# A change to a kernel

A Trainium2 kernel in raw Bass. Each change is traced through the code before it is run; then its result is given, and at the end why.

## The inputs

From the reference program:

~~~python
kernel_name = 'mk_gps_d2_gnn_r8_052da7'
~~~

The reference program's inputs, by name, type and shape:

~~~text
x: float32 [6250, 256]
src: int32 [200000]
dst: int32 [200000]
edge_type_8: int32 [200000]
L0_gnn_Wp: float32 [256, 256]
L0_gnn_a_src: float32 [1, 8, 32]
L0_gnn_a_trg: float32 [1, 8, 32]
L0_gnn_Wskip: float32 [256, 256]
L0_gnn_bias: float32 [256]
L0_mix_Wq: float32 [256, 256]
L0_mix_Wk: float32 [256, 256]
L0_mix_Wv: float32 [256, 256]
L0_mix_Wm: float32 [256, 256]
L0_mix_W1: float32 [512, 512]
L0_mix_W2: float32 [512, 256]
L0_mix_g1: float32 [256]
L0_mix_b1: float32 [256]
L0_mix_g2: float32 [256]
L0_mix_b2: float32 [256]
L0_ffn_W_fx: float32 [256, 512]
L0_ffn_b_fx: float32 [512]
L0_ffn_W_x: float32 [256, 512]
L0_ffn_b_x: float32 [512]
L0_ffn_W_slice: float32 [64, 64]
L0_ffn_b_slice: float32 [64]
L0_ffn_W_q: float32 [64, 64]
L0_ffn_W_k: float32 [64, 64]
L0_ffn_W_v: float32 [64, 64]
L0_ffn_W_out: float32 [512, 256]
L0_ffn_b_out: float32 [256]
L0_ffn_temperature: float32 [1, 8, 1, 1]
L1_gnn_weight: float32 [8, 256, 256]
L1_gnn_bias: float32 [256]
L1_mix_Wqkv: float32 [768, 256]
L1_mix_bqkv: float32 [768]
L1_mix_Wproj: float32 [256, 256]
L1_mix_bproj: float32 [256]
L1_mix_temperature: float32 [1, 8, 1, 1]
L1_ffn_gate_w: float32 [256, 8]
L1_ffn_gate_b: float32 [8]
L1_ffn_W1: float32 [8, 256, 512]
L1_ffn_b1: float32 [8, 512]
L1_ffn_W2: float32 [8, 512, 256]
L1_ffn_b2: float32 [8, 256]
~~~

## The kernel

This version passes the check below. Parts that the changes do not touch are left out, as marked.

~~~python
import struct
from contextlib import ExitStack
import concourse.bass as bass
from concourse import mybir
ALU = mybir.AluOpType
ACT = mybir.ActivationFunctionType
AX = mybir.AxisListType
F32 = mybir.dt.float32
BF16 = mybir.dt.bfloat16
I32 = mybir.dt.int32
I16 = mybir.dt.int16
RMAX = bass.bass_isa.ReduceOp.max
N, C, E = 6250, 256, 200000
P = 125
NT = N // P
H, D = 8, 32
EC = E // P
LANES = 128
# ... lines 19 to 24 left out
LN_EPS = 1e-5
NEG = -1e30
R = 8
# ... lines 28 to 53 left out
    sb = m.sb
    m.ident = sb("ident", [128, 128], F32)
    m.ones = sb("ones", [128, 128], F32)
    m.count_p = sb("count_p", [128, P], F32)
# ... lines 58 to 61 left out
        def _(pool):
            pool.memset(m.ident[:, :], 0.0).then_inc(m.s_const, 1)
            pool.memset(m.ones[:, :], 1.0).then_inc(m.s_const, 1)
            pool.memset(m.ones3[:, :], 1.0)
            pool.iota(m.count_p[:, :], [[1, P]], base=0, channel_multiplier=0,
                      allow_small_or_imprecise_dtypes=True)
            pool.wait_ge(m.s_const, 2)
            pool.affine_select(out=m.ident[:, :], in_=m.ident[:, :], compare_op=ALU.not_equal, fill=1.0,
                               base=0, pattern=[[-1, 128]], channel_multiplier=1)
# ... lines 71 to 83 left out
def row_sums(dve, m, n):
    dve.bn_stats(m.tmp[:, 6 * n:6 * n + 6], m.x[:, n, :])
def row_statistics(nc, m, mean, rstd, tmp, name):
    six = tmp[:, 0:NT * 6].rearrange("p (t s) -> p t s", s=6)
    d = tmp[:, NT * 6:NT * 7]
    v = tmp[:, NT * 7:NT * 8]
    s_var, s_std = m.sem(f"s_var_{name}"), m.sem(f"s_std_{name}")
# ... lines 91 to 105 left out
        def _(act):
            act.wait_ge(s_var, 1)
            act.activation(v, v, ACT.Sqrt).then_inc(s_std, 1)
# ... lines 109 to 111 left out
FS = 2048
# ... lines 113 to 133 left out
        def _(pool):
            pool.iota(p_i[:, :], [[0, 1]], base=0, channel_multiplier=1).then_inc(s_iota, 1)
            pool.iota(m.spare_no[:, :, :], [[0, NT], [128, 2]], base=0, channel_multiplier=1).then_inc(s_iota, 1)
            pool.iota(m.spare_node[:, :, :], [[128, NT], [0, 2]], base=NOBODY, channel_multiplier=0).then_inc(s_iota, 1)
# ... lines 138 to 155 left out
def sorts_and_rows(nc, m, a, row_i, node_f):
    with ExitStack() as ctx:
        sb, ps, sem = m.scope(nc, ctx)
        bits = lambda x: x.bitcast(I32)
        Q = FS // 4
# ... lines 161 to 167 left out
        s_fill, s_node_t, s_src = sem("se_s_fill"), sem("se_s_node_t"), sem("se_s_src")
# ... lines 169 to 172 left out
        p_t, p_a, p_b, p_kv = (ps(f"rowbank{k}", [128, 512]) for k in range(4))
# ... lines 174 to 176 left out
        s_xn, s_tr, s_xt, s_mb, s_ma, s_kmin, s_kexp, s_sc, s_kv, s_mkv, s_act, s_blocks = (sem("pr_" + x) for x in (
            "s_xn", "s_tr", "s_xt", "s_mb", "s_ma", "s_kmin", "s_kexp", "s_sc", "s_kv", "s_mkv", "s_act", "s_blocks"))
        s_out = [sem(f"pr_s_out{u}") for u in range(2)]
        s_q, s_min, s_exp, s_qf, s_num, s_mn, s_tm, s_mt, s_o, s_var, s_std, s_norm, s_xm, s_tz, s_zt, s_h, s_relu, s_y = (
            sem("mi_" + x) for x in ("s_q", "s_min", "s_exp", "s_qf", "s_num", "s_mn", "s_tm", "s_mt", "s_o", "s_var",
                                     "s_std", "s_norm", "s_xm", "s_tz", "s_zt", "s_h", "s_relu", "s_y"))
# ... lines 183 to 189 left out
        pb = lambda name, shape, dt: prep.enter_context(nc.sbuf_tensor(name, shape, dt))
# ... lines 191 to 198 left out
        spare = pb("spare", [128, NT, 2], I32)
        prep.close()
        early = ExitStack()
        eb = lambda name, shape: early.enter_context(nc.sbuf_tensor(name, shape, F32))
        prod = eb("prod", [128, 2, 2, C])
        xn = [eb(f"xn{u}", [P, C]) for u in range(2)]
        row = [eb(f"row{u}", [P, TW]) for u in range(2)]
# ... lines 206 to 226 left out
        six, ysix = sb("mi_six", [P, 2, 6], F32), sb("mi_ysix", [P, 2, 6], F32)
# ... lines 228 to 247 left out
        with m.block() as block:
            @block.sync
            def _(sp):
                def sort_work():
# ... lines 252 to 267 left out
                    for k in range(2 * COUNTED):
# ... lines 269 to 276 stand in the diff
                        yield
                def row_work():
                    sp.wait_ge(s_zero, 3)
                    sp.dma_start(m.table0[N:N + 1, :], pad_row[:, :]).then_inc(s_pad, 16)
# ... lines 281 to 289 left out
                    for n in range(NT):
# ... lines 291 to 293 left out
                        sp.dma_start(m.table0[n * P:n * P + P, :], row[n % 2][:, :]).then_inc(s_out[n % 2], 16)
# ... lines 295 to 301 left out
                weave(plan, sort=sort_work(), rows=row_work())
# ... lines 303 to 309 stand in the diff
                    dve.memset(pick[:, :, :], 0.0)
# ... lines 311 to 883 left out
        self.at = -1
# ... lines 885 to 909 left out
            def _(sp):
                all_of(sp, self.parts["sync"])
            @block.scalar
            def _(act):
                all_of(act, self.parts["scalar"])
            @block.vector
            def _(dve):
                all_of(dve, self.parts["vector"])
            @block.tensor
            def _(pe):
                all_of(pe, self.parts["tensor"])
# ... lines 921 to 932 left out
        sb, ps, sem = m.scope(nc, ctx)
# ... lines 934 to 967 left out
            def _(pool):
                pool.wait_ge(s_top, 1)
                pool.partition_all_reduce(top[:, :], top[:, :], P, RMAX).then_inc(s_all, 1)
# ... lines 971 to 977 left out
        sb, ps, sem = m.scope(nc, ctx)
# ... lines 979 to 985 left out
        diff = sb("at_diff", [128, G, H], F32)
# ... lines 987 to 1164 left out
        sb, ps, sem = m.scope(nc, ctx)
# ... lines 1166 to 1179 left out
            def _(pool):
                pool.wait_ge(s_top, 1)
                pool.partition_all_reduce(top[:, :], top[:, :], 128, RMAX).then_inc(s_all, 1)
            @block.scalar
            def _(act):
                act.wait_ge(s_gap, 1)
                act.activation(z[:, :, :], z[:, :, :], ACT.Exp, scale=-1.0).then_inc(s_exp, 1)
def attention_add(nc, m, a, acc, z):
    with ExitStack() as ctx:
        sb, ps, sem = m.scope(nc, ctx)
# ... lines 1190 to 1196 left out
            def _(sp):
                for n in range(NT):
                    if n >= 4:
                        sp.wait_ge(s_sum, n - 3)
                    sp.dma_start(skip[n % 4][:, :], m.skip_rows[n * P:n * P + P, :]).then_inc(s_skip[n % 4], 16)
            @block.scalar
            def _(act):
                for n in range(NT):
                    act.wait_ge(s_low, n + 1)
                    act.activation(low[n % 2][:, :], low[n % 2][:, :], ACT.Exp).then_inc(s_exp, 1)
# ... lines 1207 to 1235 left out
        sb, ps, sem = m.scope(nc, ctx)
# ... lines 1237 to 1246 left out
        p_t = [ps(f"sw_p_t{k}", [128, 512]) for k in range(2)]
        p_w = [ps(f"sw_p_w{k}", [128, 512]) for k in range(2)]
        p_b = ps("sw_p_b", [128, 512])
        s_zero, s_w, s_t, s_xt, s_p = (sem("sw_" + x) for x in ("s_zero", "s_w", "s_t", "s_xt", "s_p"))
        with m.block() as block:
            @block.sync
            def _(sp):
                sp.dma_start(w_x[:, :, :], a["L0_ffn_W_x"].rearrange("(c p) n -> p c n", p=128)).then_inc(s_w, 16)
                sp.dma_start(b_x1[:, :], a["L0_ffn_b_x"].rearrange("(o p) -> p o", p=128), allow_slow_non_contiguous=True).then_inc(s_w, 16)
                sp.dma_start(b_s[:, :], a["L0_ffn_b_slice"].rearrange("(o p) -> o p", o=1).broadcast_to((3, SL))).then_inc(s_w, 16)
                sp.dma_start(temp[:, :], a["L0_ffn_temperature"].rearrange("a h b c -> a (h b c)").broadcast_to((128, H))).then_inc(s_w, 16)
                sp.wait_ge(s_zero, 1)
                for k in range(2):
                    sp.dma_start(two[64 * k:64 * k + 64, 64 * k:64 * k + 64], a["L0_ffn_W_slice"]).then_inc(s_w, 16)
# ... lines 1261 to 1299 left out
def slice_weights(nc, m, w_log, b_log, swt, sx):
    with ExitStack() as ctx:
        sb, ps, sem = m.scope(nc, ctx)
        xn = [sb(f"sl_xn{u}", [P, C + 1], F32) for u in range(3)]
        xt = [sb(f"sl_xt{u}", [128, 2, P], F32) for u in range(2)]
# ... lines 1305 to 1309 left out
        p_t, p_w = ps("sl_p_t", [128, 512]), ps("sl_p_w", [128, 512])
        s_xn, s_tr, s_xt, s_log, s_sub, s_exp, s_sw, s_wt, s_swt, s_sum = (sem("sl_" + x) for x in (
# ... lines 1312 to 1318 stand in the diff
                def norm(n):
                    if n >= 3:
                        act.wait_ge(s_sum, n - 2)
                    act.activation(xn[n % 3][:, 0:C], m.x[:, n, :], ACT.Identity, scale=m.rstd[:, n:n + 1],
                                   bias=m.nmr[:, n:n + 1]).then_inc(s_xn, 1)
                def copy_xt(n):
                    act.wait_ge(s_tr, n + 1)
                    if n >= 2:
                        act.wait_ge(s_log, n - 1)
                    act.copy(xt[n % 2][:, :, :].rearrange("p c n -> p (c n)"), p_t[:, 0:2 * P]).then_inc(s_xt, 1)
# ... lines 1329 to 1379 left out
                def logits(n):
                    pe.wait_ge(s_xt, n + 1)
                    if n >= 2:
                        pe.wait_ge(s_sub, n - 1)
                    for c in range(2):
                        pe.matmul(p_l[n % 2][0:P, :], xt[n % 2][:, c, :], w_log[:, c, :], start=c == 0, stop=False)
                    pe.matmul(p_l[n % 2][0:P, :], m.ones3[:, 0:P], b_log[:, :], start=False, stop=True).then_inc(s_log, 1)
# ... lines 1387 to 1406 left out
        sb, ps, sem = m.scope(nc, ctx)
# ... lines 1408 to 1417 left out
        b_fx, norm = v[0:1, :], kt[0:1, :]
# ... lines 1419 to 1424 left out
            def _(sp):
                sp.dma_start(w_fx[:, :, :], a["L0_ffn_W_fx"].rearrange("(c p) n -> p c n", p=128)).then_inc(s_w, 16)
                sp.dma_start(b_fx[:, :], a["L0_ffn_b_fx"].rearrange("(o n) -> o n", o=1)).then_inc(s_w, 16)
                for k, w in enumerate((a["L0_ffn_W_q"], a["L0_ffn_W_k"], a["L0_ffn_W_v"])):
                    sp.dma_start(w_qkv[:, k, :], w).then_inc(s_w, 16)
                sp.wait_ge(s_pe, 2)
                sp.dma_start(w_out[:, :, :], a["L0_ffn_W_out"].rearrange("(h c) n -> c h n", c=64)).then_inc(s_w_out, 16)
# ... lines 1432 to 1522 left out
            def _(act):
                act.wait_ge(s_exp, 1)
                act.activation(att[:, :], att[:, :], ACT.Exp, scale=DS ** -0.5).then_inc(s_exp, 1)
def slice_add(nc, m, a, swt, w_back, table_w):
    with ExitStack() as ctx:
        sb, ps, sem = m.scope(nc, ctx)
        bias = sb("so_bias", [P, C], F32)
# ... lines 1530 to 1533 left out
            def _(sp):
                sp.dma_start(bias[:, :], a["L0_ffn_b_out"].rearrange("(o c) -> o c", o=1).broadcast_to((P, C))).then_inc(s_b, 16)
                for c in range(2):
                    sp.dma_start(table_w[:, c, :, :], a["L1_gnn_weight"][:, 128 * c:128 * c + 128, :].rearrange("r p o -> p r o")).then_inc(m.s_table_w, 16)
            @block.tensor
            def _(pe):
                for n in range(NT):
                    if n >= 4:
                        pe.wait_ge(s_x, n - 3)
                    for o in range(4):
                        mm = pe.matmul(p_o[n % 4][0:P, 0:C], swt[:, n, o, :], w_back[:, o, :], start=o == 0, stop=o == 3)
                    mm.then_inc(s_o, 1)
# ... lines 1546 to 1568 left out
def relation_table(nc, m, w, row_i, node_f):
    with ExitStack() as ctx:
        sb, ps, sem = m.scope(nc, ctx)
        bits = lambda x: x.bitcast(I32)
        Q = FS // 4
        xn = [sb(f"rt_xn{u}", [P, C], F32) for u in range(2)]
        xt = [sb(f"rt_xt{u}", [128, 2, P], F32) for u in range(2)]
        row = [sb(f"rt_row{u}", [P, R, C], F32) for u in range(2)]
        keys = [sb(f"rt_keys{u}", [128, FS], F32) for u in range(2)]
        turned = sb("rt_turned", [128, FS], F32)
        p_t = [ps(f"rt_p_t{u}", [128, 512]) for u in range(2)]
        p_w = [ps(f"rt_p_w{k}", [128, 512]) for k in range(4)]
        p_k = [ps(f"rt_p_k{k}", [128, 512]) for k in range(2)]
        s_xn, s_tr, s_xt, s_mm, s_bank = (sem("rt_" + x) for x in (
            "s_xn", "s_tr", "s_xt", "s_mm", "s_bank"))
# ... lines 1584 to 1588 left out
            def _(sp):
                sp.dma_start(keys[0][:, :], m.src_keys).then_inc(s_keys, 16)
                for n in range(NT):
                    sp.wait_ge(s_bank, 4 * n + 4)
                    sp.dma_start(m.table1.rearrange("(n r) c -> n r c", r=R)[n * P:n * P + P, :, :],
                                 row[n % 2][:, :, :]).then_inc(s_out[n % 2], 16)
                for u in range(2):
                    sp.wait_ge(s_out[u], NT // 2 * 16)
            @block.scalar
            def _(act):
                def norm(n):
                    if n >= 2:
                        act.wait_ge(s_tr, n - 1)
                    act.activation(xn[n % 2][:, :], m.x[:, n, :], ACT.Identity, scale=m.rstd[:, n:n + 1],
                                   bias=m.nmr[:, n:n + 1]).then_inc(s_xn, 1)
# ... lines 1604 to 1757 left out
QUAD_AT = 52
NC = H + 1
def relational_plan():
    pairs, early = CH // 2, 11 * (QUAD_AT + 1) // 2
# ... lines 1762 to 1775 left out
def relational_mix(nc, m, a, row_i, node_f, acc):
    with ExitStack() as ctx:
        sb, ps, sem = m.scope(nc, ctx)
# ... lines 1779 to 1781 left out
        s_hot, s_agg, s_acc, s_edge_b = (sem("ag_" + x) for x in ("s_hot", "s_agg", "s_acc", "s_edge_b"))
# ... lines 1783 to 1786 left out
        xn = sb("mo_xn", [P, C], F32)
        xt = sb("mo_xt", [128, 2, P], F32)
        sq = xn
        root = [sb(f"mo_root{u}", [P, H], F32) for u in range(2)]
# ... lines 1791 to 1795 left out
        m_far = sb("m_far", [128, 2, 2, HALF], F32)
# ... lines 1797 to 1803 stand in the diff
        b_term = prod[1][0:3, 4, :, :].rearrange("p s i -> p (s i)").bitcast(BF16)
# ... lines 1805 to 1811 left out
        p_t, p_k, p_v, p_q = p_f[:, 0:2 * P], p_f[0:P, 0:C], p_f[0:P, C:2 * C], p_f[0:P, C:2 * C]
# ... lines 1813 to 1816 left out
        p_y = p_n[2:4]
# ... lines 1818 to 1820 left out
        s_xn, s_tr, s_xt, s_kv, s_sq, s_sum, s_root, s_v, s_k, s_prod, s_fold = (sem("mo_" + x) for x in (
            "s_xn", "s_tr", "s_xt", "s_kv", "s_sq", "s_sum", "s_root", "s_v", "s_k", "s_prod", "s_fold"))
        r_xn, r_tr, r_xt, r_q, r_sq, r_sum, r_root, r_qn, r_prod, r_turn, r_part, r_mul, r_y, r_yn, r_ty, r_yt, r_o, r_x = (
            sem("qa_" + x) for x in ("s_xn", "s_tr", "s_xt", "s_q", "s_sq", "s_sum", "s_root", "s_qn", "s_prod", "s_turn",
                                     "s_part", "s_mul", "s_y", "s_yn", "s_ty", "s_yt", "s_o", "s_x"))
        plan, bank, free = relational_plan()
        with nc.Block() as block:
            @block.gpsimd
            def _(pool):
                for i in range(CH // 2):
                    if i >= RING:
                        pool.wait_ge(s_agg, i - RING + 1)
                    for j in range(2):
                        pool.indirect_dma_start(out=rows[:, i % RING, j, :], out_offset=None, in_=m.table1,
                                                in_offset=bass.IndirectOffsetOnAxis(ap=row_i[:, 2 * i + j:2 * i + j + 1], axis=0)
# ... lines 1836 to 1842 stand in the diff
                    sp.dma_start(b_in[:, lo:lo + wide.shape[1]], wide.broadcast_to((3, wide.shape[1]))).then_inc(s_w, 16)
# ... lines 1844 to 1912 left out
            def _(dve):
# ... lines 1914 to 1936 left out
                def row_work():
                    for f in MIX_FRAMES:
                        k, i, q = f + 1, f - QUAD_AT + 1, f - QUAD_AT + 2
                        e = f - QUAD_AT - 1
                        for t in range(SLOTS):
# ... lines 1942 to 2013 left out
                            if 0 <= q < NT and t == 16:
                                dve.wait_ge(r_sq, q + 1)
                                dve.tensor_reduce(root[0][:, :], heads(sq[:, :]), AX.X, ALU.add).then_inc(r_sum, 1)
                            yield
                def one_hot(n):
                    dve.tensor_tensor(hot[n % 2][:, :, :], m.count_p[:, :].unsqueeze(1).broadcast_to((128, HOTS, P)),
                                      node_f[:, n * HOTS:n * HOTS + HOTS].unsqueeze(2).broadcast_to((128, HOTS, P)),
                                      ALU.is_equal).then_inc(s_hot, 1)
                def edge_work():
                    for i in range(CH // 2):
                        for j in range(2):
                            n, g = divmod(2 * i + j, G)
                            if g == 0:
                                tiles = ahead if n > 0 else tiles_of(nc, mybir.EngineType.DVE, m.tile_src, 0)
# ... lines 2028 to 2034 stand in the diff
# ... lines 2035 to 2041 left out
# ... lines 2042 to 2048 stand in the diff
# ... lines 2049 to 2051 left out
            def _(pe):
# ... lines 2053 to 2189 left out
                pe.wait_ge(s_zero, 1)
# ... lines 2191 to 2218 stand in the diff
        w2 = sb("ex_w2", [128, NE, 4, C], F32)
# ... lines 2220 to 2226 stand in the diff
        hid = [space[:, HID_AT + 2 * u:HID_AT + 2 * u + 2, :].rearrange("p h c -> p (h c)") for u in range(2)]
        back = space[:, BACK_AT:BACK_AT + 2 * RING_G, :].rearrange("p (r k) c -> p r k c", k=2)
        xt = [sb(f"ex_xt{u}", [128, 2, 2 * P], F32) for u in range(2)]
        prob = sb("ex_prob", [P, NT, NE], F32)
# ... lines 2231 to 2244 stand in the diff
        place = sb("ex_place", [128, 2, NT], I32)
# ... lines 2246 to 2267 stand in the diff
        pairs = NT // 2
        def experts_of(engine, g):
            return nc.values_load_multi_w_load_instructions(
                chunk_e[0:1, MG * g:MG * g + MG], engines=[engine], min_val=0, max_val=NE - 1,
                skip_runtime_bounds_check_because="the number of an expert is a count from 0, made at most NE - 1")[1]
        with m.block() as block:
            @block.sync
            def _(sp):
                sp.dma_start(w_g[:, :, :], a["L1_ffn_gate_w"].rearrange("(c p) e -> p c e", p=128)).then_inc(s_g, 16)
                sp.dma_start(b_g[:, :], a["L1_ffn_gate_b"].rearrange("(o e) -> o e", o=1).broadcast_to((P, NE))).then_inc(s_g, 16)
# ... lines 2278 to 2280 left out
                    sp.dma_start(w2[:, :, k, :], a["L1_ffn_W2"][:, 128 * k:128 * k + 128, :].rearrange("e p n -> p e n")).then_inc(s_w, 16)
# ... lines 2282 to 2292 stand in the diff
                        sp.dma_start(m.moe_out[LANES * k:LANES * k + LANES, :], ys[:, k % RY, :]).then_inc(s_st[k % RY], 16)
# ... lines 2294 to 2299 left out
            def _(act):
# ... lines 2301 to 2317 stand in the diff
                        if c >= 1:
                            act.wait_ge(s_y, c)
                        act.copy(ht[(c + 1) % 2].rearrange("p q n -> p (q n)"), p_u[(c + 1) % 2][:, :]).then_inc(s_ht, 1)
# ... lines 2321 to 2324 left out
            def _(pool):
                pool.affine_select(out=before[:, :, :], in_=m.ones[0:P, 0:NE * NE].rearrange("p (e j) -> p e j", e=NE),
                                   compare_op=ALU.is_gt, fill=0.0, base=0, pattern=[[1, NE], [-1, NE]],
# ... lines 2328 to 2340 stand in the diff
                    r = n % RING_G
# ... lines 2342 to 2348 left out
            def _(dve):
# ... lines 2350 to 2358 left out
                def ranks(g):
# ... lines 2360 to 2372 left out
                    dve.tensor_tensor(same[:, :, :, :], same[:, :, :, :],
                                      before[:, :, :].unsqueeze(1).broadcast_to((P, GT, NE, NE)), ALU.mult)
                    dve.drain()
# ... lines 2376 to 2415 stand in the diff
                for s, k in enumerate((1, 2, 4)):
                    dve.tensor_tensor(num[(s + 1) % 2][:, k:NE], num[s % 2][:, k:NE], num[s % 2][:, 0:NE - k], ALU.add)
# ... lines 2418 to 2441 stand in the diff
                dve.drain()
# ... lines 2443 to 2446 left out
                def copy_turned(c):
                    dve.wait_ge(s_tc, c + 1)
                    if c >= 2:
                        dve.wait_ge(s_h, c - 1)
                    dve.tensor_copy(xtc[c % 2][:, :, :].rearrange("p c n -> p (c n)"), p_t[c % 2][:, 0:2 * LANES]).then_inc(s_xtc, 1)
# ... lines 2452 to 2482 left out
            def _(pe):
                pe.wait_ge(s_g, 32)
                def gate(i):
                    pe.wait_ge(s_xt, i + 1)
# ... lines 2487 to 2489 left out
                    for j in range(2):
                        at = NE * (2 * (i % 5) + j)
                        for c in range(2):
# ... lines 2493 to 2498 stand in the diff
                        pe.wait_ge(s_xt, i - 1)
                    for c in range(2):
                        for j in range(2):
# ... lines 2502 to 2514 stand in the diff
                        pe.wait_ge(s_xtc, c - 1)
# ... lines 2516 to 2535 left out
                def back_to_rows(c, e):
# ... lines 2537 to 2539 left out
                    for q in range(4):
                        mm = pe.matmul(p_y[c % 2][:, 0:C], ht[c % 2][:, q, :],
# ... lines 2542 to 2548 stand in the diff
                        k = c + 2
                        if k % MG == 0:
# ... lines 2551 to 2558 left out
def program(nc, a, out):
    with ExitStack() as ctx:
        m = Shared()
        m.sb = lambda name, shape, dt: ctx.enter_context(nc.sbuf_tensor(name, shape, dt))
        m.sem = lambda name: ctx.enter_context(nc.semaphore(name))
        m.block = nc.Block
# ... lines 2565 to 2578 left out
        def scope(nc, inner):
            return (lambda name, shape, dt: inner.enter_context(nc.sbuf_tensor(name, shape, dt)),
                    lambda name, shape: inner.enter_context(nc.psum_tensor(name, shape, F32)),
                    phase_semaphore)
        m.scope = scope
        m.table0 = nc.dram_tensor("table0", (N + 1, TW), F32).ap()
# ... lines 2585 to 2591 stand in the diff
        m.mean = m.sb("mean", [P, NT], F32)
        m.rstd = m.sb("rstd", [P, NT], F32)
        m.nmr = m.sb("nmr", [P, NT], F32)
        m.tmp = m.sb("tmp", [P, NT * 8], F32)
# ... lines 2596 to 2598 left out
        early = lambda name, shape, dt: sorted_edges.enter_context(nc.sbuf_tensor(name, shape, dt))
# ... lines 2600 to 2619 left out
        with ExitStack() as relational:
# ... lines 2621 to 2625 left out
            with ExitStack() as tables:
                table_w = tables.enter_context(nc.sbuf_tensor("table_w", [128, 2, R, C], F32))
                with ExitStack() as slices:
# ... lines 2629 to 2643 left out
                    shift_of(nc, m, m.mean, m.rstd, m.nmr)
                relation_table(nc, m, table_w, row_src, node_src)
# ... lines 2646 to 2657 stand in the diff
        def _(dve):
            dve.scalar_tensor_tensor(out=nmr[:, :], in0=mean[:, :], scalar=-1.0, in1=rstd[:, :],
                                     op0=ALU.mult, op1=ALU.mult)
# ... lines 2661 to 2684 left out
~~~

## The check

Each version is built for the chip and then run in the instruction-level simulator with its race detector on. The run must end, and the outputs must be finite and agree with the reference within bounds. A version can fail by a data race, a semaphore race, a deadlock, NaN or inf, wrong values, a read of memory that it has not written, or a refusal by the build. The simulator fills memory that was never written with NaN and refuses most reads of bytes that still belong to an earlier tile.

## Change 1, to the kernel above

~~~diff
--- before.py
+++ after.py
@@ -269,8 +269,6 @@
                         yield
                     sp.wait_ge(s_src, 1)
                     sp.dma_start(m.src_keys, keys[0][:, :]).then_inc(s_kept, 16)
-                    sp.dma_start(m.moe_in[0:MC * LANES, :].rearrange("(p a) (h c) -> p (a h) c", p=LANES, h=2),
-                                 m.ones[:, :].unsqueeze(1).broadcast_to((128, 2 * MC, 128))).then_inc(s_fill, 16)
                     sp.dma_start(m.moe_out[MC * LANES:, :].rearrange("(p a) (h c) -> p (a h) c", p=LANES, h=2),
                                  m.ones[:, :].unsqueeze(1).broadcast_to((128, 6, 128))).then_inc(s_fill, 16)
                     for k in range(SORTED):
@@ -303,7 +301,7 @@
                 sp.wait_ge(s_node_t, 1)
                 sp.dma_start(m.node_t.rearrange("(p e) -> p e", p=128), keys[0][:, FS // 2:FS].bitcast(BF16)).then_inc(s_fill, 16)
                 sp.wait_ge(s_kept, 16)
-                sp.wait_ge(s_fill, 48)
+                sp.wait_ge(s_fill, 32)
             @block.vector
             def _(dve):
                 def sort_work():
@@ -1312,7 +1310,14 @@
             "s_xn", "s_tr", "s_xt", "s_log", "s_sub", "s_exp", "s_sw", "s_wt", "s_swt", "s_sum"))
         zero = sb("sl_zero", [128, C + 1], F32)
         s_zero = sem("sl_s_zero")
+        s_fill = sem("sl_s_fill")
         with m.block() as block:
+            @block.sync
+            def _(sp):
+                for e in range(NE):
+                    sp.dma_start(m.moe_in[CAP * e:CAP * e + CAP, :].rearrange("(p a) (h c) -> p (a h) c", p=LANES, h=2),
+                                 m.ones[:, :].unsqueeze(1).broadcast_to((128, 2 * CAP // LANES, 128))).then_inc(s_fill, 16)
+                sp.wait_ge(s_fill, 16 * NE)
             @block.scalar
             def _(act):
                 act.wait_ge(s_zero, 1)
@@ -1797,7 +1802,8 @@
         v_sum = sb("v_sum", [3, 2, HALF], BF16)
         part = [sb(f"qa_part{k}", [128, 4, P], F32) for k in range(2)]
         z = sb("qa_z", [P, H], F32)
-        y = sb("qa_y", [P, C], F32)
+        y_all = sb("qa_y", [128, C], F32)
+        y = y_all[0:P, :]
         yt = sb("qa_yt", [128, 2, P], F32)
         zero = prod[0][:, 0, :, :].rearrange("p s i -> p (s i)")
         b_in, b_rest = (prod[1][0:3, k:k + 2, :, :].rearrange("p h s i -> p (h s i)") for k in (0, 2))
@@ -1836,7 +1842,7 @@
                                                 ).then_inc(s_gath[i % RING], 16)
             @block.sync
             def _(sp):
-                sp.dma_start(y[:, :], a["L1_gnn_bias"].rearrange("(o c) -> o c", o=1).broadcast_to((P, C))).then_inc(s_edge_b, 16)
+                sp.dma_start(y_all[:, :], a["L1_gnn_bias"].rearrange("(o c) -> o c", o=1).broadcast_to((128, C))).then_inc(s_edge_b, 16)
                 sp.dma_start(w[:, :, :], a["L1_mix_Wqkv"][:, C:3 * C].rearrange("(c p) n -> p c n", p=128)).then_inc(s_w, 16)
                 for lo, bias in ((0, a["L1_mix_bqkv"][C:3 * C]), (2 * C, a["L1_mix_bqkv"][0:C]), (3 * C, a["L1_mix_bproj"])):
                     wide = bias.rearrange("(o n) -> o n", o=1)
@@ -2028,7 +2034,7 @@
                             if 2 * i + j > 0:
                                 dve.wait_ge(s_acc, 2 * i + j)
                             dve.wait_ge(s_agg, i + 1)
-                            row = acc[:, bass.ds(tiles[g], 1), :].rearrange("p o w -> p (o w)")
+                            row = acc[0:P, bass.ds(tiles[g], 1), :].rearrange("p o w -> p (o w)")
                             dve.tensor_tensor(row, row, p_edge[bank[i]][0:P, C * j:C * j + C], ALU.add).then_inc(s_acc, 1)
                             if g == G - 2 and n + 1 < NG:
                                 ahead = tiles_of(nc, mybir.EngineType.DVE, m.tile_src, n + 1)
@@ -2042,7 +2048,7 @@
                 dve.drain().then_inc(s_zero, 1)
                 one_hot(0)
                 dve.wait_ge(s_edge_b, 16)
-                dve.tensor_copy(acc[:, :, :], y[:, :].unsqueeze(1).broadcast_to((P, NT, C)))
+                dve.tensor_copy(acc[:, :, :], y_all[:, :].unsqueeze(1).broadcast_to((128, NT, C)))
                 dve.wait_ge(s_w, 80)
                 dve.tensor_scalar(temp[:, :], temp[:, :], Q_SCALE ** 2, None, ALU.mult)
                 three_terms(dve, m, b_in, b_rest, b_term, b3[:, :])
@@ -2191,28 +2197,18 @@
                 for p_z in p_n + p_m[1:]:
                     pe.matmul(p_z[:, :], zero[:, 0:128], zero, start=True, stop=False, skip_group_check=True)
                 weave(plan, edges=edge_work(), rows=row_work())
-def relational_add(nc, m, acc):
-    with m.block() as block:
-        @block.vector
-        def _(dve):
-            for n in range(NT + 1):
-                if n < NT:
-                    dve.scalar_tensor_tensor(out=m.x[:, n, :], in0=acc[:, n, :], scalar=0.0, in1=m.x[:, n, :],
-                                             op0=ALU.max, op1=ALU.add)
-                if n >= 1:
-                    row_sums(dve, m, n - 1)
-                dve.drain()
 FH = 512
 NE = 8
 GT = 10
 MC = (2 * N + NE * (LANES - 1)) // LANES
 MG = 15
+CAP = -(-N // LANES) * LANES
 RX, RY, LA = 8, 6, 5
 BIAS_AT = RX + RY
 HID_AT = BIAS_AT + 2 * NE
 BACK_AT = HID_AT + 4
 RING_G = (NT - BACK_AT) // 2
-def experts(nc, m, a, out):
+def experts(nc, m, a, space, spare, spare_half, out):
     with ExitStack() as ctx:
         sb, ps, sem = m.scope(nc, ctx)
         w1 = sb("ex_w1", [128, 2, NE, FH], F32)
@@ -2220,7 +2216,6 @@
         b2 = sb("ex_b2", [128, NE, C], F32)
         w_g = sb("ex_w_g", [128, 2, NE], F32)
         b_g = sb("ex_b_g", [P, NE], F32)
-        space = sb("ex_space", [128, NT, C], F32)
         xn = space[0:P, :, :]
         xs, ys = space[:, 0:RX, :], space[:, RX:RX + RY, :]
         b1 = space[:, BIAS_AT:HID_AT, :].rearrange("p (e h) c -> p e (h c)", h=2)
@@ -2231,14 +2226,19 @@
         rank = sb("ex_rank", [P, NT, NE], F32)
         col = sb("ex_col", [P, NT], F32)
         over = sb("ex_over", [P, GT, NE, NE], F32)
-        same = sb("ex_same", [P, GT, NE, NE], F32)
+        same = spare_half[0:P, 0:2 * GT * NE * NE].bitcast(F32).rearrange("p (t e j) -> p t e j", t=GT, e=NE)
         before = sb("ex_before", [P, NE, NE], F32)
         tri_f = sb("ex_tri_f", [P, P], F32)
         tri = sb("ex_tri", [P, P], BF16)
         full = sb("ex_full", [P, P], BF16)
         sel = sb("ex_sel", [P, NT, NE], BF16)
         run = [sb(f"ex_run{u}", [P, NT, NE], F32) for u in range(2)]
-        pos = sb("ex_pos", [P, NT, NE], F32)
+        sel_sum = sb("ex_sel_sum", [P, NE], BF16)
+        sel_part = sb("ex_sel_part", [P, NE], F32)
+        region_i = sb("ex_region_i", [P, NE], I32)
+        region = sb("ex_region", [P, NE], F32)
+        place_f = sb("ex_place_f", [P, 2, NT], F32)
+        place_in = sb("ex_place_in", [128, 2, NT], I32)
         num = [sb(f"ex_num{u}", [P, NE], F32) for u in range(2)]
         num_i = sb("ex_num_i", [P, NE], I32)
         base = sb("ex_base", [P, NE], F32)
@@ -2246,22 +2246,29 @@
         cw = sb("ex_cw", [P, 2, NT], F32)
         chunk_f = sb("ex_chunk_f", [1, MC], F32)
         chunk_e = sb("ex_chunk_e", [1, MC], I16)
-        xtc = [sb(f"ex_xtc{u}", [128, 2, LANES], F32) for u in range(2)]
-        ht_both = sb("ex_ht", [128, 2, 4, LANES], F32)
+        chunk_at = sb("ex_chunk_at", [1, MC], I32)
+        xtc = [spare[:, 8 * LANES + 2 * LANES * u:8 * LANES + 2 * LANES * u + 2 * LANES].bitcast(F32)
+               .rearrange("p (c n) -> p c n", c=2) for u in range(2)]
+        ht_both = spare[:, 0:8 * LANES].bitcast(F32).rearrange("p (u q n) -> p u q n", u=2, q=4)
         ht = [ht_both[:, u, :, :] for u in range(2)]
         chunk_ge = ht_both[0:1, :, :, :].rearrange("p u q n -> p (u q n)")[:, 0:MC * NE].rearrange("p (c e) -> p c e", e=NE)
         p_t = [ps(f"ex_p_t{k}", [128, 512]) for k in range(2)]
         p_g = [ps(f"ex_p_g{k}", [128, 512]) for k in range(2)]
         p_h = [ps(f"ex_p_h{k}", [128, 512]) for k in range(2)]
         p_y = [ps(f"ex_p_y{k}", [128, 512]) for k in range(2)]
-        p_pre, p_tot = p_h
+        p_pos = [p[0:P, 0:GT * NE].rearrange("p (t e) -> p t e", e=NE) for p in p_h]
+        p_tot = p_y[0]
         p_u = p_g
         s_g, s_w, s_tri, s_xn, s_tr, s_xt, s_gate, s_logit, s_sub, s_exp, s_sel, s_pre, s_place, s_scat = (
             sem("ex_" + x) for x in ("s_g", "s_w", "s_tri", "s_xn", "s_tr", "s_xt", "s_gate", "s_logit", "s_sub", "s_exp",
                                      "s_sel", "s_pre", "s_place", "s_scat"))
         s_b1, s_tc, s_xtc, s_h, s_hid, s_gelu, s_u, s_ht, s_y, s_ys, s_fin, s_out = (sem("ex_" + x) for x in (
             "s_b1", "s_tc", "s_xtc", "s_h", "s_hid", "s_gelu", "s_u", "s_ht", "s_y", "s_ys", "s_fin", "s_out"))
-        s_clear = sem("ex_s_clear")
+        s_var, s_std, s_norm, s_pos, s_in, s_tot = (sem("ex_" + x) for x in ("s_var", "s_std", "s_norm", "s_pos", "s_in", "s_tot"))
+        six = m.tmp[:, 0:NT * 6].rearrange("p (t s) -> p t s", s=6)
+        part_of = lambda x, g: x[:, GT * g:GT * g + GT]
+        diff, var = m.tmp[:, NT * 6:NT * 7], m.tmp[:, NT * 7:NT * 8]
+        groups, half = NT // GT, GT // 2
         s_xs = [sem(f"ex_s_xs{r}") for r in range(RX)]
         s_st = [sem(f"ex_s_st{r}") for r in range(RY)]
         s_back = [sem(f"ex_s_back{r}") for r in range(RING_G)]
@@ -2282,11 +2289,17 @@
                 sp.dma_start(b2[:, :, :], a["L1_ffn_b2"].rearrange("(o e) c -> o e c", o=1).broadcast_to((128, NE, C))).then_inc(s_w, 16)
                 sp.wait_ge(s_scat, 32 * NT)
                 sp.dma_start(b1, a["L1_ffn_b1"].rearrange("(o e) n -> o e n", o=1).broadcast_to((128, NE, FH))).then_inc(s_b1, 16)
+                sp.wait_ge(s_place, 1)
+                starts = {}
                 for c in range(MC + LA):
                     if c < MC:
+                        if c % MG == 0:
+                            starts = nc.values_load_multi_w_load_instructions(
+                                chunk_at[0:1, c:c + MG], engines=[mybir.EngineType.SP], min_val=0, max_val=NE * CAP - LANES,
+                                skip_runtime_bounds_check_because="made at most the last chunk of the last region")[1]
                         if c >= RX:
                             sp.wait_ge(s_tc, c - RX + 1)
-                        sp.dma_start(xs[:, c % RX, :], m.moe_in[LANES * c:LANES * c + LANES, :]).then_inc(s_xs[c % RX], 16)
+                        sp.dma_start(xs[:, c % RX, :], m.moe_in[bass.ds(starts[c % MG], LANES), :]).then_inc(s_xs[c % RX], 16)
                     if c >= LA:
                         k = c - LA
                         sp.wait_ge(s_ys, k + 1)
@@ -2301,17 +2314,28 @@
                 def exps(g):
                     act.wait_ge(s_sub, g + 1)
                     act.activation(prob[:, GT * g:GT * g + GT, :], prob[:, GT * g:GT * g + GT, :], ACT.Exp).then_inc(s_exp, 1)
-                for i in range(pairs):
-                    for j in range(2):
-                        n = 2 * i + j
-                        if n % GT == 0:
-                            act.wait_ge(s_clear, n // GT + 1)
-                        ins = act.activation(xn[:, n, :], m.x[:, n, :], ACT.Identity, scale=m.rstd[:, n:n + 1],
-                                             bias=m.nmr[:, n:n + 1])
-                    ins.then_inc(s_xn, 1)
-                    if i >= 7 and (i - 7) % 5 == 0:
-                        exps((i - 7) // 5)
-                exps(NT // GT - 1)
+                def root(g):
+                    act.wait_ge(s_var, g + 1)
+                    act.activation(part_of(var, g), part_of(var, g), ACT.Sqrt).then_inc(s_std, 1)
+                def copy_turned(i):
+                    act.wait_ge(s_tr, i + 1)
+                    if i >= 2:
+                        act.wait_ge(s_gate, i - 1)
+                    act.copy(xt[i % 2][:, :, :].rearrange("p c n -> p (c n)"), p_t[i % 2][:, 0:4 * P]).then_inc(s_xt, 1)
+                root(0)
+                for g in range(groups):
+                    act.wait_ge(s_norm, g + 1)
+                    for i in range(half * g, half * g + half):
+                        for n in (2 * i, 2 * i + 1):
+                            ins = act.activation(xn[:, n, :], m.x[:, n, :], ACT.Identity, scale=m.rstd[:, n:n + 1],
+                                                 bias=m.nmr[:, n:n + 1])
+                        ins.then_inc(s_xn, 1)
+                        if i > half * g:
+                            copy_turned(i - 1)
+                    copy_turned(half * g + half - 1)
+                    if g + 1 < groups:
+                        root(g + 1)
+                    exps(g)
                 for c in range(-2, MC - 1):
                     if c + 1 >= 0:
                         act.wait_ge(s_u, c + 2)
@@ -2328,13 +2352,17 @@
                                    channel_multiplier=0).then_inc(s_tri, 1)
                 pool.affine_select(out=tri_f[:, :], in_=m.ones[0:P, 0:P], compare_op=ALU.is_gt, fill=0.0, base=0,
                                    pattern=[[1, P]], channel_multiplier=-1).then_inc(s_tri, 1)
-                pool.iota(place[:, :, :], [[3 * NT, 2], [3, NT]], base=MC * LANES - P, channel_multiplier=1).then_inc(s_tri, 1)
-                pool.wait_ge(s_xn, pairs)
-                pool.wait_ge(s_place, 1)
+                pool.iota(place[:, :, :], [[0, 2], [0, NT]], base=MC * LANES - P, channel_multiplier=1).then_inc(s_tri, 1)
+                pool.iota(place_in[:, :, :], [[3 * NT, 2], [3, NT]], base=NE * CAP - P, channel_multiplier=1).then_inc(s_tri, 1)
+                pool.iota(region_i[:, :], [[CAP, NE]], base=0, channel_multiplier=0).then_inc(s_tri, 1)
                 for n in range(NT):
+                    if n % GT == 0:
+                        pool.wait_ge(s_xn, half * (n // GT + 1))
+                        pool.wait_ge(s_in, n // GT + 1)
                     for k in range(2):
-                        pool.indirect_dma_start(out=m.moe_in, out_offset=bass.IndirectOffsetOnAxis(ap=place[:, k, n:n + 1], axis=0),
+                        pool.indirect_dma_start(out=m.moe_in, out_offset=bass.IndirectOffsetOnAxis(ap=place_in[:, k, n:n + 1], axis=0),
                                                 in_=space[:, n, :], in_offset=None).then_inc(s_scat, 16)
+                pool.wait_ge(s_place, 2)
                 for r in range(RY):
                     pool.wait_ge(s_st[r], 16 * ((MC - 1 - r) // RY + 1))
                 for n in range(NT):
@@ -2376,40 +2404,70 @@
                     dve.tensor_tensor(over[:, :, :, :], over[:, :, :, :], same[:, :, :, :], ALU.add)
                     dve.drain()
                     dve.tensor_reduce(rank[:, GT * g:GT * g + GT, :], over[:, :, :, :], AX.X, ALU.add)
-                for g in range(NT // GT):
-                    dve.memset(space[96:128, GT * g:GT * g + GT, :], 0.0).then_inc(s_clear, 1)
-                dve.wait_ge(s_tri, 3)
-                dve.wait_ge(s_g, 32)
+                def add(g):
+                    for n in range(GT * g, GT * g + GT + 1):
+                        if n < GT * g + GT:
+                            dve.scalar_tensor_tensor(out=m.x[:, n, :], in0=space[0:P, n, :], scalar=0.0, in1=m.x[:, n, :],
+                                                     op0=ALU.max, op1=ALU.add)
+                        if n > GT * g:
+                            row_sums(dve, m, n - 1)
+                        dve.drain()
+                    s, mean, d, v = six[:, GT * g:GT * g + GT, :], part_of(m.mean, g), part_of(diff, g), part_of(var, g)
+                    dve.tensor_tensor(mean, s[:, :, 1], s[:, :, 4], ALU.add)
+                    dve.tensor_tensor(d, s[:, :, 1], s[:, :, 4], ALU.subtract)
+                    dve.tensor_tensor(v, s[:, :, 2], s[:, :, 5], ALU.add)
+                    dve.drain()
+                    dve.tensor_scalar(mean, mean, 0.5, None, ALU.mult)
+                    dve.scalar_tensor_tensor(out=d, in0=d, scalar=0.25, in1=d, op0=ALU.mult, op1=ALU.mult)
+                    dve.tensor_scalar(v, v, 1.0 / C, LN_EPS, ALU.mult, ALU.add)
+                    dve.drain()
+                    dve.tensor_tensor(v, v, d, ALU.add).then_inc(s_var, 1)
+                def norm(g):
+                    dve.wait_ge(s_std, g + 1)
+                    dve.reciprocal(part_of(m.rstd, g), part_of(var, g))
+                    dve.drain()
+                    dve.scalar_tensor_tensor(out=part_of(m.nmr, g), in0=part_of(m.mean, g), scalar=-1.0, in1=part_of(m.rstd, g),
+                                             op0=ALU.mult, op1=ALU.mult).then_inc(s_norm, 1)
+                def choose(g):
+                    ranks(g)
+                    dve.drain()
+                    chosen = sel[:, GT * g:GT * g + GT, :]
+                    dve.tensor_scalar(chosen, rank[:, GT * g:GT * g + GT, :], 2.0, None, ALU.is_lt).then_inc(s_sel, 1)
+                    dve.drain()
+                    dve.tensor_reduce(sel_part[:, :], chosen.rearrange("p t e -> p e t"), AX.X, ALU.add)
+                    dve.drain()
+                    dve.wait_ge(s_pos, g + 1)
+                    at = run[0][:, 0:GT, :]
+                    dve.tensor_tensor(at, p_pos[g % 2], region[:, :].unsqueeze(1).broadcast_to((P, GT, NE)), ALU.add)
+                    dve.tensor_tensor(sel_sum[:, :], sel_sum[:, :], sel_part[:, :], ALU.add).then_inc(s_tot, 1)
+                    dve.drain()
+                    for k in range(2):
+                        dve.scalar_tensor_tensor(out=run[1][:, GT * k:GT * k + GT, :], in0=rank[:, GT * g:GT * g + GT, :],
+                                                 scalar=float(k), in1=at, op0=ALU.is_equal, op1=ALU.mult)
+                    dve.drain()
+                    here = place_f[:, :, GT * g:GT * g + GT]
+                    dve.tensor_reduce(here, run[1][:, 0:2 * GT, :].rearrange("p (k t) e -> p k t e", k=2), AX.X, ALU.add)
+                    dve.drain()
+                    dve.tensor_copy(place_in[0:P, :, GT * g:GT * g + GT], here).then_inc(s_in, 1)
+                add(0)
+                dve.wait_ge(s_tri, 5)
                 dve.tensor_copy(tri[:, :], tri_f[:, :])
                 dve.memset(full[:, :], 1.0)
-                for i in range(pairs):
-                    dve.wait_ge(s_tr, i + 1)
-                    if i >= 2:
-                        dve.wait_ge(s_gate, i - 1)
-                    dve.tensor_copy(xt[i % 2][:, :, :].rearrange("p c n -> p (c n)"), p_t[i % 2][:, 0:4 * P]).then_inc(s_xt, 1)
-                    if i >= 5 and i % 5 == 0:
-                        logits(i // 5 - 1)
-                    if i >= 7 and (i - 7) % 5 == 0:
-                        ranks((i - 7) // 5)
-                logits(NT // GT - 1)
-                ranks(NT // GT - 1)
-                dve.drain()
-                dve.tensor_scalar(sel[:, :, :], rank[:, :, :], 2.0, None, ALU.is_lt).then_inc(s_sel, 1)
+                dve.memset(sel_sum[:, :], 0.0)
+                dve.tensor_copy(region[:, :], region_i[:, :])
+                norm(0)
+                dve.wait_ge(s_g, 32)
+                for g in range(groups):
+                    if g + 1 < groups:
+                        add(g + 1)
+                    logits(g)
+                    if g + 1 < groups:
+                        norm(g + 1)
+                    choose(g)
                 dve.wait_ge(s_pre, 1)
-                tot = p_tot[0:P, 0:NT * NE].rearrange("p (t e) -> p t e", e=NE)
-                dve.tensor_copy(run[0][:, :, :], tot)
-                dve.drain()
-                at, k = 0, 1
-                while k < NT:
-                    dve.tensor_tensor(run[1 - at][:, k:NT, :], run[at][:, k:NT, :], run[at][:, 0:NT - k, :], ALU.add)
-                    dve.tensor_copy(run[1 - at][:, 0:k, :], run[at][:, 0:k, :])
-                    dve.drain()
-                    at, k = 1 - at, 2 * k
-                dve.tensor_scalar(num_i[:, :], run[at][:, NT - 1, :], float(LANES - 1), None, ALU.add)
-                dve.tensor_tensor(pos[:, :, :], run[at][:, :, :], tot, ALU.subtract)
+                dve.tensor_scalar(num_i[:, :], p_tot[0:P, 0:NE], float(LANES - 1), None, ALU.add)
                 dve.drain()
                 dve.tensor_scalar(num_i[:, :], num_i[:, :], 7, None, ALU.logical_shift_right)
-                dve.tensor_tensor(pos[:, :, :], pos[:, :, :], p_pre[0:P, 0:NT * NE].rearrange("p (t e) -> p t e", e=NE), ALU.add)
                 dve.drain()
                 dve.tensor_copy(num[0][:, :], num_i[:, :])
                 dve.drain()
@@ -2418,24 +2476,36 @@
                     dve.tensor_copy(num[(s + 1) % 2][:, 0:k], num[s % 2][:, 0:k])
                     dve.drain()
                 dve.tensor_tensor(base[:, :], num[1][:, :], num_i[:, :], ALU.subtract)
+                dve.tensor_scalar(num[0][:, :], num_i[:, :], -float(LANES), float(CAP), ALU.mult, ALU.add)
+                last = NE - 1
+                ge = chunk_ge[:, :, 0:last]
+                dve.tensor_tensor(ge, m.count_p[0:1, 0:MC].unsqueeze(2).broadcast_to((1, MC, last)),
+                                  num[1][0:1, 0:last].unsqueeze(1).broadcast_to((1, MC, last)), ALU.is_ge)
                 dve.drain()
-                dve.scalar_tensor_tensor(out=pos[:, :, :], in0=base[:, :].unsqueeze(1).broadcast_to((P, NT, NE)),
-                                         scalar=float(LANES), in1=pos[:, :, :], op0=ALU.mult, op1=ALU.add)
+                dve.tensor_reduce(chunk_f[:, :], ge, AX.X, ALU.add)
+                dve.drain()
+                dve.tensor_copy(chunk_e[:, :], chunk_f[:, :])
+                dve.tensor_tensor(ge, ge, num[0][0:1, 0:last].unsqueeze(1).broadcast_to((1, MC, last)), ALU.mult)
+                dve.drain()
+                dve.tensor_reduce(chunk_f[:, :], ge, AX.X, ALU.add)
+                dve.drain()
+                dve.scalar_tensor_tensor(out=chunk_f[:, :], in0=m.count_p[0:1, 0:MC], scalar=float(LANES), in1=chunk_f[:, :],
+                                         op0=ALU.mult, op1=ALU.add)
+                dve.drain()
+                dve.tensor_scalar(chunk_at[:, :], chunk_f[:, :], float(NE * CAP - LANES), None, ALU.min)
+                dve.drain().then_inc(s_place, 1)
+                dve.scalar_tensor_tensor(out=base[:, :], in0=base[:, :], scalar=float(LANES), in1=region[:, :],
+                                         op0=ALU.mult, op1=ALU.subtract)
                 dve.drain()
                 for k in range(2):
-                    dve.scalar_tensor_tensor(out=run[k][:, :, :], in0=rank[:, :, :], scalar=float(k), in1=pos[:, :, :],
-                                             op0=ALU.is_equal, op1=ALU.mult)
+                    dve.scalar_tensor_tensor(out=run[k][:, :, :], in0=rank[:, :, :], scalar=float(k),
+                                             in1=base[:, :].unsqueeze(1).broadcast_to((P, NT, NE)), op0=ALU.is_equal, op1=ALU.mult)
                 dve.drain()
                 for k in range(2):
                     dve.tensor_reduce(cw[:, k, :], run[k][:, :, :], AX.X, ALU.add)
                 dve.drain()
-                dve.tensor_copy(place[0:P, :, :], cw[:, :, :]).then_inc(s_place, 1)
-                dve.tensor_tensor(chunk_ge[:, :, :], m.count_p[0:1, 0:MC].unsqueeze(2).broadcast_to((1, MC, NE)),
-                                  num[1][0:1, :].unsqueeze(1).broadcast_to((1, MC, NE)), ALU.is_ge)
-                dve.drain()
-                dve.tensor_reduce(chunk_f[:, :], chunk_ge[:, :, :], AX.X, ALU.add)
-                dve.drain()
-                dve.tensor_scalar(chunk_e[:, :], chunk_f[:, :], float(NE - 1), None, ALU.min).then_inc(s_place, 1)
+                dve.tensor_tensor(place[0:P, :, :], cw[:, :, :], place_f[:, :, :], ALU.add)
+                dve.drain().then_inc(s_place, 1)
                 for k in range(2):
                     dve.scalar_tensor_tensor(out=run[k][:, :, :], in0=rank[:, :, :], scalar=float(k), in1=prob[:, :, :],
                                              op0=ALU.is_equal, op1=ALU.mult)
@@ -2493,6 +2563,21 @@
                             mm = pe.matmul(p_g[g % 2][0:P, at:at + NE], xt[i % 2][:, c, P * j:P * j + P], w_g[:, c, :],
                                            start=c == 0, stop=c == 1)
                     mm.then_inc(s_gate, 1)
+                def positions(g):
+                    pe.wait_ge(s_sel, g + 1)
+                    if g >= 1:
+                        pe.wait_ge(s_tot, g)
+                    if g >= 2:
+                        pe.wait_ge(s_in, g - 1)
+                    p, chosen = p_pos[g % 2], sel[:, GT * g:GT * g + GT, :]
+                    mm = pe.matmul(p, tri[:, :], chosen, start=True, stop=False, skip_group_check=True)
+                    if g >= 1:
+                        mm = pe.matmul(p, full[:, :], sel_sum[:, :].unsqueeze(1).broadcast_to((P, GT, NE)), start=False,
+                                       stop=False, skip_group_check=True)
+                    for t in range(GT - 1):
+                        mm = pe.matmul(p[:, t + 1:GT, :], full[:, :], chosen[:, t:t + 1, :].broadcast_to((P, GT - 1 - t, NE)),
+                                       start=False, stop=t == GT - 2, skip_group_check=True)
+                    mm.then_inc(s_pos, 1)
                 for i in range(pairs):
                     pe.wait_ge(s_xn, i + 1)
                     if i >= 2:
@@ -2502,13 +2587,15 @@
                             at = (2 * c + j) * P
                             mm = pe.transpose(p_t[i % 2][:, at:at + P], xn[:, 2 * i + j, 128 * c:128 * c + 128], m.ident[0:P, 0:P])
                     mm.then_inc(s_tr, 1)
-                    if i >= 1:
+                    if i >= 1 and i % half > 0:
                         gate(i - 1)
-                gate(pairs - 1)
-                pe.wait_ge(s_sel, 1)
-                flat = sel[:, :, :].rearrange("p t e -> p (t e)")
-                pe.matmul(p_pre[0:P, 0:NT * NE], tri[:, :], flat, start=True, stop=True)
-                pe.matmul(p_tot[0:P, 0:NT * NE], full[:, :], flat, start=True, stop=True).then_inc(s_pre, 1)
+                    if i % half == half - 1:
+                        gate(i)
+                    if i >= half and i % half == 2:
+                        positions(i // half - 1)
+                positions(groups - 1)
+                pe.wait_ge(s_tot, groups)
+                pe.matmul(p_tot[0:P, 0:NE], full[:, :], sel_sum[:, :], start=True, stop=True).then_inc(s_pre, 1)
                 def turn(c):
                     pe.wait_ge(s_xs[c % RX], 16 * (c // RX + 1))
                     if c >= 2:
@@ -2542,7 +2629,7 @@
                                        w2[:, bass.ds(e, 1), q, :].rearrange("p o n -> p (o n)"), start=q == 0, stop=q == 3)
                     mm.then_inc(s_y, 1)
                 pe.wait_ge(s_w, 112)
-                pe.wait_ge(s_place, 2)
+                pe.wait_ge(s_place, 1)
                 lists = {}
                 for c in range(-3, MC):
                     if 0 <= c + 2 < MC:
@@ -2585,7 +2672,7 @@
         m.skip_rows = nc.dram_tensor("skip_rows", (N, C), F32).ap()
         m.table1 = nc.dram_tensor("table1", (R * N, C), F32).ap()
         m.node_t = nc.dram_tensor("node_t", (FS * LANES,), BF16).ap()
-        m.moe_in = nc.dram_tensor("moe_in", ((MC + 3) * LANES, C), F32).ap()
+        m.moe_in = nc.dram_tensor("moe_in", (NE * CAP + 3 * LANES, C), F32).ap()
         m.moe_out = nc.dram_tensor("moe_out", ((MC + 3) * LANES, C), F32).ap()
         constants(nc, m)
         m.x = m.sb("x", [P, NT, C], F32)
@@ -2646,12 +2733,9 @@
             t.run(nc, m)
             m.block = nc.Block
             clear_semaphores()
-            acc = hold("acc1", [P, NT, C], F32)
+            acc = hold("acc1", [128, NT, C], F32)
             relational_mix(nc, m, a, row_src, node_src, acc)
-            relational_add(nc, m, acc)
-        row_statistics(nc, m, m.mean, m.rstd, m.tmp, "moe")
-        shift_of(nc, m, m.mean, m.rstd, m.nmr)
-        experts(nc, m, a, out)
+            experts(nc, m, a, acc, row_src, node_src, out)
 def shift_of(nc, m, mean, rstd, nmr):
     with m.block() as block:
         @block.vector
~~~

### Trace

1. Hunks in order.
- The sort block loses the `moe_in` fill, and its wait drops from 48 to 32.
- `slice_weights` gains semaphore `sl_s_fill` and a sync stream of 8 fills.
- `y` becomes a view of the 128-row `y_all`. `acc` is 128 rows, `row` becomes `acc[0:P,...]`, and the initial copy covers 128 rows.
- `relational_add` goes, with the outer `row_statistics` and `shift_of`. `CAP` is new.
- `experts` takes `space`, `spare`, `spare_half`. `same`, `xtc` and `ht_both` become views, and `pos` goes.
- New tiles are `sel_sum`, `sel_part`, `region_i`, `region`, `place_f`, `place_in`, `chunk_at`. `p_pos` lies in `p_h`, `p_tot` in `p_y[0]`. Six semaphores are new and `s_clear` goes.
- SP loads chunk starts. ACT takes roots and transposed copies, Pool scatters per group, DVE has `add`, `norm`, `choose`, and PE has `positions`.
- `moe_in` grows, and `acc1` and the call change.

2. Fills. Before there were three on the sort's `s_fill` (48). Two remain, and 32 is their full count. CAP = 49*128 = 6272. Each new fill is destination [128, 98, 128] and source `ones` broadcast to (128, 98, 128), which agree. Per engine that is 8*98 = 784 runs, far below 65,535. `sp.wait_ge(s_fill, 16 * NE)` demands all 128, so all fills land before the block ends. Whether the left-out part of `slice_weights` has another sync stream is not printed.

3. Rows 125 to 127 of the scatter source. The memset of `space[96:128]` is gone, and the DMA reads `space[:, n, :]` on 128 partitions. Who writes the last three? `y_all` is loaded on 128 rows, DVE waits `s_edge_b` 16, then copies `acc[:, :, :]` for 128 rows. That writes them. The edge add takes `acc[0:P]` against `p_edge[..][0:P]`, matching shapes.

4. Scatter rows. `place_in` on partition p = 125..127 is 50176-125+p+3n+150k, so 50176 up to 50176+2+147+150 = 50475. `moe_in` has 50176+384 = 50560 rows. All are distinct, as the Trainium skill's DMA page demands of indices within one scatter. Real rows are region + position, with position at most 6249 < 6272. `place` on those partitions is 13440..13442 (MC = 13516//128 = 105), inside the `moe_out` pad, and only gathered.

5. `s_tri`. Pool increments on `before`, `tri_f`, `place`, `place_in`, `region_i`: five, and DVE waits 5. The partial write of `place_in[0:P]` follows the iota through that wait, and Pool's read follows `s_in`. Closed.

6. `add(g)` and normalization. For g = 0, n runs 0..10. `row_sums(n-1)` reads x written before the previous drain, and the last trip only sums. Mean and difference are drained before scaling. The variance is (M2a+M2b)/256 + eps + d*d/4, correct for two halves. `s_var` g+1 frees `root(g)`, `s_std` g+1 frees `norm(g)`, and the reciprocal is drained before `nmr`. ACT overwrites `xn` of group g only after `s_norm` g+1, behind all of `add(g)`'s reads, while `add(g+1)` touches other tiles.

7. Can the streams lock? DVE: add0, norm0, add1, logits0, norm1, choose0. ACT: root0, pairs 0..4 with copies, root1, exps0. `copy_turned(4)` needs `s_tr` 5 and `s_gate` 3, and PE runs gate(2) at i = 3. PE at i = 4 issues gate(3), then gate(4), whose `s_xt` 5 comes from that copy. root1 needs `s_var` 2, which add1 gives before logits0 blocks. norm1 needs `s_std` 2 from root1, queued ahead of exps0. exps0 needs `s_sub` 1 from logits0.
PE at i = 5, 6, 7 needs `s_xn` 8, which ACT gives after `s_norm` 2. Then gate(6), then positions(0), waiting for `s_sel` 1. choose0 gives that before waiting for `s_pos`. Middle: positions(1) at i = 12 needs `s_sel` 2, given after norm2, which depends on logits1 and `s_gate` 10, done at i = 9. Last: positions(3) at i = 22, positions(4) after the loop, then `s_tot` 5. No cycle. `ranks` must meet `exps` in left-out lines; either way exps0 is reachable.

8. PSUM in `positions`. The first matmul has start=True over all 80 columns of bank g%2, later ones start=False. Tile t+1 onward receives the totals of tile t for t = 0..8. By the PSUM page, bits set by the first make the rest add. Reuse: positions(2) waits `s_tot` 2 and `s_in` 1, so choose0's read of that bank is over. The read in choose(g) follows `s_pos` g+1. Could DVE update `sel_sum` while PE reads it? The update follows `s_pos` g+1, and the next PE read waits `s_tot`. Closed. `p_tot` is read before `s_place` 1, which PE awaits before using `p_y`; `p_h` is ordered likewise.

9. Numbers. `sel_sum` holds at most 50 per partition, exact in BF16, and the reduction writes F32 `sel_part`. `tri` keeps j > p, an exclusive prefix. `here` is [P, 2, 10] from `run[1][:, 0:20, :]`, and fits.

10. Chunk starts. The scan ends in `num[1]` (0 to 1 to 0 to 1). `num[0]` = CAP - 128*num_e is written after the last drained read. Summing the gaps of passed experts plus 128c gives CAP*e + 128(c - base_e). Chunks past the end belong to expert 7 and clamp at 50048, over filled or scattered rows. `chunk_e` is at most 7. Each rewrite of `chunk_f` and `ge` follows a drain. `place` = (128*base - region) + (region + position), the `moe_out` row of the chunk order. `drain().then_inc(s_place)` covers `chunk_e` and `chunk_at`, and PE and SP wait 1. SP also waits `s_scat` 1600, the full 100 DMAs, so xs reads and overwrites of `space` come after every scatter. SP reloads 15 starts at c = 0, 15, ..., 90.

11. Views. `ht_both` takes 1024 words and `xtc` ends at word 1536. 200000 edges need at least 1563 columns of `row_src`, so it fits if that tile has one per chunk as its indexing shows. `same` needs 1280 halves = 640 floats = 10*8*8, given a 2-byte `node_src`, whose declaration is left out. `chunk_ge` uses 840 of 1024 words, finished before ACT writes `ht`. The earlier readers of both tiles end with `relational_mix`.

12. Space. Large items in bytes: x 51200, acc 51200, w1 and w2 65536, b2 8192, `row_src` and `node_src` at most about 12288 if FS wide. These make 188416. over 2560, prob and rank 3200, run 3200, sel 800, xt 4000, tmp 1600, constants about 1600, statistics 600, triangles and `before` about 1260, places and cw 1600, chunks 1050, small about 700: roughly 210600, without `tile_src`, against about 212,800. This is close, and the declarations of several tiles are left out, so it cannot be settled. With about 1600 columns instead of 2048 there are over 2 KiB more. Six new semaphores against one removed are likewise not countable here.

13. Weighing. No ordering, value or index fault was found. Residual risk is the SBUF total and unseen lines. The riskiest new access is Pool's scatter of a group while ACT and DVE still work on later ones; `pool.wait_ge(s_xn, half * (n // GT + 1))` with `pool.wait_ge(s_in, n // GT + 1)` closes it. The forecast is a pass.

Verdict before the run: it passes the check (chance of passing: 80 in 100).

### Result

The version passed the check. It also gave the right result on a Trainium2 chip.

## Why change 1 passed

A near version failed with a data race:

~~~text
RaceCondition: Single-core race (core 0)
READ(ex_sel_part) without proper synchronization with prior op WRITE(ex_sel_part) which is DVE instruction #11112, but this READ is only synchronized with DVE instructions through #11111.
Prior Instruction I-105379 : DVE TensorReduce out=[dt.float32@ex_sel_part_set:[[8, 125], [1, 8]]] in=[dt.bfloat16@ex_sel_set:[[400, 125], [1, 8], [8, 10]]] op=AluOpType.add axis=AxisListType.X 
Current Instruction I-105382 : DVE TensorTensor out=[dt.bfloat16@ex_sel_sum_set:[[8, 125], [1, 8]]] in=[dt.bfloat16@ex_sel_sum_set:[[8, 125], [1, 8]], dt.float32@ex_sel_part_set:[[8, 125], [1, 8]]] op=AluOpType.add  update:S[ex_s_tot]++1
~~~

From that version to this one:

~~~diff
--- before.py
+++ after.py
@@ -2436,4 +2436,5 @@
                     dve.drain()
                     dve.tensor_reduce(sel_part[:, :], chosen.rearrange("p t e -> p e t"), AX.X, ALU.add)
+                    dve.drain()
                     dve.wait_ge(s_pos, g + 1)
                     at = run[0][:, 0:GT, :]
~~~

The place that could most easily break is the running total in `choose(g)`. `tensor_reduce(sel_part[:, :], ...)` writes `sel_part`, and `dve.tensor_tensor(sel_sum[:, :], sel_sum[:, :], sel_part[:, :], ALU.add)` reads it on the same engine. The `dve.drain()` right after the reduction orders the two.

The near version lacks only that drain. Its message names the pair: TensorReduce I-105379 writes `ex_sel_part`, and TensorTensor I-105382 reads it, synchronized only through #11111 while the write is #11112.

The remaining `dve.wait_ge(s_pos, g + 1)` cannot stand in. `positions(g)` starts from `s_sel`, whose increment sits on the comparison before the reduction, so `s_pos` says nothing about `sel_part`. The `at` addition between the pair is no synchronization for the checker either.

The deciding rule is the message's: a later Vector instruction must be synchronized with the earlier write. The vector engine page likewise says program order does not make a same-engine read-after-write safe, but it measured one intervening Vector operation as enough to remove the stale read. The `at` addition is such an operation, so page and message differ here. Harm from the near version on a chip: not run.

The trace in hindsight. The ordering checks of steps 7 and 8 carried the pass, and their counts hold. The trace never examined the reduction into `sel_part` and its reader: step 8 closed only the `sel_sum` exchange with PE, and step 9 only the dtypes.

Step 10 is false in "clamp at 50048": `ALU.min` with `NE * CAP - LANES` = 50048 changes only larger starts. With 13 chunks per expert, chunk 104 starts at 43904 + 13*128 = 45568, unclamped; the rows are still filled ones. Step 12's "Six new semaphores against one removed" counts only `experts`: `sl_s_fill` is new as well, and the removed `row_statistics` call takes `s_var_moe` and `s_std_moe` away.

Steps 11 and 12 rested on left-out declarations of `row_src`, `node_src` and other tiles, step 2 on unseen streams. The build and run settle the SBUF and semaphore doubts, and the chip gave the right result.

To carry over. When a change adds a small Vector reduction whose result a nearby Vector instruction reads, find the drain or the wait that covers that reduction; a wait on another engine counts only if that engine had itself waited, directly or through others, for the reduction or for a later Vector computation.
